# Earlier loading of the first edge-attribute groups, and a split zeroing of the node accumulator

A Trainium2 kernel in raw Bass, reviewed for correctness before it was run.

## The reference

~~~python
import numpy as np
import jax
import jax.numpy as jnp
def _softmax(x, axis=-1):
    return jax.nn.softmax(x, axis=axis)
def _gelu(x):
    return jax.nn.gelu(x, approximate=True)
def _silu(x):
    return jax.nn.silu(x)
def _sigmoid(x):
    return jax.nn.sigmoid(x)
def _layernorm(x, axis=-1, eps=1e-05):
    m = jnp.mean(x, axis=axis, keepdims=True)
    v = jnp.var(x, axis=axis, keepdims=True)
    return (x - m) / jnp.sqrt(v + eps)
def _scatter_add(tgt, idx, src, axis=0):
    return tgt.at[idx].add(src)
def _segment_sum(src, seg, n):
    return jax.ops.segment_sum(src, seg, n)
kernel_name = 'mk_gnn_preln_d2_gnn_r8_e4c010'
def setup_inputs(seed: int=0):
    np.random.seed(seed)
    _w = jnp.asarray
    def _rec_inputs():
        import jax
        import jax.numpy as jnp
        _gk = jax.random.key(seed)
        x = -8.776e-05 + 1 * jax.random.normal(jax.random.fold_in(_gk, 1), (2500, 256), jnp.float32)
        src = jax.random.randint(jax.random.fold_in(_gk, 2), (40000,), 0, 2500, jnp.int32)
        dst = jax.random.randint(jax.random.fold_in(_gk, 3), (40000,), 0, 2500, jnp.int32)
        _o = jnp.argsort(dst, stable=True)
        src = src[_o]
        dst = dst[_o]
        edge_attr_128 = -8.513e-05 + 0.999844 * jax.random.normal(jax.random.fold_in(_gk, 12), (40000, 128), jnp.float32)
        edge_attr_64 = 0.000167468 + 1.0002 * jax.random.normal(jax.random.fold_in(_gk, 13), (40000, 64), jnp.float32)
        return (x, src, dst, edge_attr_128, edge_attr_64)
    x, src, dst, edge_attr_128, edge_attr_64 = _rec_inputs()
    def _L0_gnn_setup():
        import jax, jax.numpy as jnp
        import numpy as np
        N = 2500
        E = 40000
        IN = 256
        HID = 512
        OUT = 256
        H = 4
        C1 = HID // 2 // H
        NEG_SLOPE = 0.2
        def gat_conv(x, src, dst, W, a_s, a_d, b, heads, ch):
            h = (x @ W).reshape(-1, heads, ch)
            al_s = jnp.einsum('nhc,hc->nh', h, a_s)
            al_d = jnp.einsum('nhc,hc->nh', h, a_d)
            e = jax.nn.leaky_relu(al_s[src] + al_d[dst], NEG_SLOPE)
            m = jax.ops.segment_max(e, dst, num_segments=N)
            ex = jnp.exp(e - m[dst])
            denom = jax.ops.segment_sum(ex, dst, num_segments=N)
            alpha = ex / denom[dst]
            out = jax.ops.segment_sum(alpha[:, :, None] * h[src], dst, num_segments=N)
            return out.reshape(-1, heads * ch) + b
        key = jax.random.key(seed)
        ks = jax.random.split(key, 10)
        s = 0.1
        return {'x': jax.random.normal(ks[0], (N, IN), jnp.float32), 'edge_index': jax.random.randint(ks[1], (2, E), 0, N, dtype=jnp.int64), 'W1': jax.random.normal(ks[2], (IN, H * C1), jnp.float32) * s, 'att_src1': jax.random.normal(ks[3], (H, C1), jnp.float32) * s, 'att_dst1': jax.random.normal(ks[4], (H, C1), jnp.float32) * s, 'b1': jax.random.normal(ks[5], (H * C1,), jnp.float32) * s, 'W2': jax.random.normal(ks[6], (H * C1, OUT), jnp.float32) * s, 'att_src2': jax.random.normal(ks[7], (1, OUT), jnp.float32) * s, 'att_dst2': jax.random.normal(ks[8], (1, OUT), jnp.float32) * s, 'b2': jax.random.normal(ks[9], (OUT,), jnp.float32) * s}
    _L0_gnn_all = _L0_gnn_setup()
    _L0_gnn_in = {k: v for k, v in _L0_gnn_all.items() if k in ('W1', 'att_src1', 'att_dst1', 'b1', 'W2', 'att_src2', 'att_dst2', 'b2')}
    del _L0_gnn_all
    def _L1_gnn_setup():
        import jax, jax.numpy as jnp
        import numpy as np
        N_NODES = 2500
        N_EDGES = 80000
        DIM_NODE = 256
        DIM_EDGE = 128
        N_CENTERS = 64
        DIM_HIDDEN = 128
        key = jax.random.key(seed)
        ks = jax.random.split(key, 12)
        inp = {'node_h': jax.random.normal(ks[0], (N_NODES, DIM_NODE), dtype=jnp.float32), 'edge_h': jax.random.normal(ks[1], (N_EDGES, DIM_EDGE), dtype=jnp.float32), 'dist': jax.random.normal(ks[2], (N_EDGES, N_CENTERS), dtype=jnp.float32), 'src': jax.random.randint(ks[3], (N_EDGES,), 0, N_NODES, dtype=jnp.int32), 'dst': jax.random.randint(ks[4], (N_EDGES,), 0, N_NODES, dtype=jnp.int32), 'W_node': jax.random.normal(ks[5], (DIM_NODE, DIM_HIDDEN), dtype=jnp.float32) / np.sqrt(DIM_NODE), 'b_node': jnp.zeros((DIM_HIDDEN,), dtype=jnp.float32), 'W_edge': jax.random.normal(ks[6], (DIM_EDGE, DIM_HIDDEN), dtype=jnp.float32) / np.sqrt(DIM_EDGE), 'b_edge': jnp.zeros((DIM_HIDDEN,), dtype=jnp.float32), 'W_dist': jax.random.normal(ks[7], (N_CENTERS, DIM_HIDDEN), dtype=jnp.float32) / np.sqrt(N_CENTERS), 'b_dist': jnp.zeros((DIM_HIDDEN,), dtype=jnp.float32), 'W_comb': jax.random.normal(ks[8], (2 * DIM_HIDDEN, DIM_NODE), dtype=jnp.float32) / np.sqrt(2 * DIM_HIDDEN)}
        return inp
    _L1_gnn_all = _L1_gnn_setup()
    _L1_gnn_in = {k: v for k, v in _L1_gnn_all.items() if k in ('W_node', 'b_node', 'W_edge', 'b_edge', 'W_dist', 'b_dist', 'W_comb')}
    del _L1_gnn_all
    return {'x': x, 'src': src, 'dst': dst, 'edge_attr_128': edge_attr_128, 'edge_attr_64': edge_attr_64, 'L0_gnn_W1': _L0_gnn_in['W1'], 'L0_gnn_att_src1': _L0_gnn_in['att_src1'], 'L0_gnn_att_dst1': _L0_gnn_in['att_dst1'], 'L0_gnn_b1': _L0_gnn_in['b1'], 'L0_gnn_W2': _L0_gnn_in['W2'], 'L0_gnn_att_src2': _L0_gnn_in['att_src2'], 'L0_gnn_att_dst2': _L0_gnn_in['att_dst2'], 'L0_gnn_b2': _L0_gnn_in['b2'], 'L1_gnn_W_node': _L1_gnn_in['W_node'], 'L1_gnn_b_node': _L1_gnn_in['b_node'], 'L1_gnn_W_edge': _L1_gnn_in['W_edge'], 'L1_gnn_b_edge': _L1_gnn_in['b_edge'], 'L1_gnn_W_dist': _L1_gnn_in['W_dist'], 'L1_gnn_b_dist': _L1_gnn_in['b_dist'], 'L1_gnn_W_comb': _L1_gnn_in['W_comb']}
def reference(x, src, dst, edge_attr_128, edge_attr_64, L0_gnn_W1, L0_gnn_att_src1, L0_gnn_att_dst1, L0_gnn_b1, L0_gnn_W2, L0_gnn_att_src2, L0_gnn_att_dst2, L0_gnn_b2, L1_gnn_W_node, L1_gnn_b_node, L1_gnn_W_edge, L1_gnn_b_edge, L1_gnn_W_dist, L1_gnn_b_dist, L1_gnn_W_comb):
    import jax
    import jax.numpy as jnp
    def _L0_gnn_ref(x, edge_index, W1, att_src1, att_dst1, b1, W2, att_src2, att_dst2, b2):
        import jax, jax.numpy as jnp
        import numpy as np
        N = 2500
        E = 40000
        IN = 256
        HID = 512
        OUT = 256
        H = 4
        C1 = HID // 2 // H
        NEG_SLOPE = 0.2
        def gat_conv(x, src, dst, W, a_s, a_d, b, heads, ch):
            h = (x @ W).reshape(-1, heads, ch)
            al_s = jnp.einsum('nhc,hc->nh', h, a_s)
            al_d = jnp.einsum('nhc,hc->nh', h, a_d)
            e = jax.nn.leaky_relu(al_s[src] + al_d[dst], NEG_SLOPE)
            m = jax.ops.segment_max(e, dst, num_segments=N)
            ex = jnp.exp(e - m[dst])
            denom = jax.ops.segment_sum(ex, dst, num_segments=N)
            alpha = ex / denom[dst]
            out = jax.ops.segment_sum(alpha[:, :, None] * h[src], dst, num_segments=N)
            return out.reshape(-1, heads * ch) + b
        loop = jnp.arange(N, dtype=edge_index.dtype)
        src = jnp.concatenate([edge_index[0], loop])
        dst = jnp.concatenate([edge_index[1], loop])
        h1 = jax.nn.relu(gat_conv(x, src, dst, W1, att_src1, att_dst1, b1, H, C1))
        return gat_conv(h1, src, dst, W2, att_src2, att_dst2, b2, 1, OUT)
    def _L1_gnn_ref(node_h, edge_h, dist, src, dst, W_node, b_node, W_edge, b_edge, W_dist, b_dist, W_comb):
        import jax, jax.numpy as jnp
        import numpy as np
        N_NODES = 2500
        N_EDGES = 80000
        DIM_NODE = 256
        DIM_EDGE = 128
        N_CENTERS = 64
        DIM_HIDDEN = 128
        node_proj = node_h @ W_node + b_node
        m1 = node_proj[src] * (dist @ W_dist + b_dist)
        m2 = edge_h @ W_edge + b_edge
        m = jnp.tanh(jnp.concatenate([m1, m2], axis=1) @ W_comb)
        h = jax.ops.segment_sum(m, dst, num_segments=N_NODES)
        h = h / jnp.linalg.norm(h, axis=1, keepdims=True)
        return h
    edge_index = jnp.stack([src, dst])
    h = jnp.maximum(_layernorm(x, axis=-1), 0.0)
    x = x + _L0_gnn_ref(h, edge_index, L0_gnn_W1, L0_gnn_att_src1, L0_gnn_att_dst1, L0_gnn_b1, L0_gnn_W2, L0_gnn_att_src2, L0_gnn_att_dst2, L0_gnn_b2)
    h = jnp.maximum(_layernorm(x, axis=-1), 0.0)
    x = x + _L1_gnn_ref(h, edge_attr_128, edge_attr_64, src, dst, L1_gnn_W_node, L1_gnn_b_node, L1_gnn_W_edge, L1_gnn_b_edge, L1_gnn_W_dist, L1_gnn_b_dist, L1_gnn_W_comb)
    return x
_drawn_inputs = setup_inputs
def setup_inputs(seed=0):
    import zlib
    import numpy as np
    out = dict(_drawn_inputs(seed))
    spreads = {'L1_gnn_b_node': (0.0, 0.8), 'L1_gnn_b_edge': (0.0, 1.47), 'L1_gnn_b_dist': (0.0, 0.8)}
    factors = {'L0_gnn_att_dst1': 4.672,
     'L0_gnn_att_src2': 8.0,
     'L0_gnn_att_dst2': 32.936,
     'edge_attr_128': 3.62,
     'edge_attr_64': 3.383,
     'L1_gnn_W_edge': 3.619,
     'L1_gnn_W_dist': 3.406}
    for name, (base, spread) in spreads.items():
        noise = np.random.default_rng([zlib.crc32(name.encode()), seed]).standard_normal(out[name].shape)
        drawn = base * np.exp(spread * noise) if base else spread * noise
        out[name] = jnp.asarray(drawn.astype(out[name].dtype))
    for name, factor in factors.items():
        out[name] = (out[name] * factor).astype(out[name].dtype)
    return out
~~~

## The kernel before

This version passed the check below.

Parts that the change does not touch are left out, as marked.

~~~python
from contextlib import ExitStack
import concourse.bass as bass
from concourse import mybir
FP32 = mybir.dt.float32
BF16 = mybir.dt.bfloat16
I32 = mybir.dt.int32
ALU = mybir.AluOpType
ACT = mybir.ActivationFunctionType
AX_X = mybir.AxisListType.X
P = 128
N, E = 2500, 40000
D = 256
HID = 128
DE, DC = 128, 64
NT = (N + P - 1) // P
NPAD = NT * P
NLAST = N - (NT - 1) * P
TE = 125
ET = E // TE
KR = 4
ER = ET // KR
EC = KR * TE
STEPS = ET + NT
VC = 4
VP = STEPS // VC
RING = 20
SUM_LAG = 3
LIST = 10
LOAD = 12
GROUP = 5
PER_ITER = 2 * GROUP
FIRST_PART = ET // 2
ATTRS = 2 * 2 * GROUP * 128
EARLY_A, EARLY_B = 2, 1
NOW_A, NOW_B = 34, 6
NA = 125
NB = N // NA
DIV_SHIFT = 16
DIV_MUL = -(-(1 << DIV_SHIFT) // NB)
NEG = -1.0e38
SKIP = 1 << 20
SLOPE = 0.2
EPS = 1e-5
# ... lines 44 to 55 left out
class Kernel:
    def __init__(self, nc, ctx):
        self.nc, self.ctx = nc, ctx
        self.sems = []
    def sb(self, name, shape, dt=FP32, ctx=None):
        return (ctx or self.ctx).enter_context(self.nc.sbuf_tensor(name, shape, dt))
    def ps(self, name, shape, dt=FP32, ctx=None):
        return (ctx or self.ctx).enter_context(self.nc.psum_tensor(name, shape, dt))
    def sem(self, name):
        self.sems.append(self.nc.alloc_semaphore(name=name))
# ... lines 66 to 70 left out
    def dram(self, name, shape, dt=FP32):
        return self.nc.dram_tensor(name, shape, dt).ap()
# ... lines 73 to 110 left out
class Rows:
    def __init__(self, k, name, width, early, first_column, ctx):
        self.early = [(j + 1) * RING // early - 1 for j in range(early)]
        self.slot = {s: n for n, s in enumerate(s for s in range(RING) if s not in self.early)}
# ... lines 115 to 121 left out
    def end_column(self, n):
        return self.first_column + self.columns * n
    def keep(self, k, pool, table_dram, n):
        v = n // len(self.early) * RING + self.early[n % len(self.early)]
        pool.indirect_dma_start(self.kept[:, n, :], None, table_dram,
# ... lines 127 to 443 left out
def rolled_with(eng, n, upto, body):
# ... lines 445 to 449 left out
    body(n - 1, upto >= n)
def step_list(eng, regs, table, i, n):
    eng.load(regs, table[0:1, bass.ds(i, 1), 0:len(regs)].rearrange("a i s -> a (i s)"))
    return [eng.snap(r, min_val=0, max_val=n - 1) for r in regs]
def load_weights(k, block, tmp, bank, x, w1, att_s1, att_d1, b1, w2, att_s2, att_d2, b2, w_node, b_node, w_edge, b_edge,
                 w_dist, b_dist, w_comb):
    nc = k.nc
    H, C = att_s1.shape
# ... lines 458 to 477 left out
    def _(act):
# ... lines 479 to 483 left out
        act.dma_start(k.b2[:, :], everywhere(b2, D)).then_inc(loaded, 16)
        act.dma_start(k.bn[:, :], everywhere(b_node, HID)).then_inc(loaded, 16)
        act.dma_start(k.w_dist[DC:DC + 1, :], b_dist.rearrange("(a n) -> a n", a=1)).then_inc(loaded, 16)
        act.dma_start(be[:, :], b_edge.rearrange("(n a) -> n a", a=1)).then_inc(loaded, 16)
        act.dma_start(k.w1[:, :, 0:D], w1.rearrange("(c p) n -> p c n", p=P)).then_inc(loaded, 16)
        act.dma_start(k.w2[:, :, 0:D], w2.rearrange("(c p) n -> p c n", p=P)).then_inc(loaded, 16)
        act.dma_start(k.wn[:, :, :], w_node.rearrange("(c p) n -> p c n", p=P)).then_inc(loaded, 16)
        act.dma_start(k.w_comb1[:, :], w_comb[0:HID, :]).then_inc(loaded, 16)
        act.dma_start(wc2[:, :], w_comb[HID:2 * HID, :]).then_inc(loaded, 16)
        act.dma_start(we[:, :], w_edge).then_inc(loaded, 16)
        act.dma_start(k.w_dist[0:DC, :], w_dist).then_inc(loaded, 16)
        act.wait_ge(preset, 1)
        act.dma_start(k.x[:, 0:NT - 1, :], x[0:(NT - 1) * P, :].rearrange("(i p) c -> p i c", p=P)).then_inc(loaded, 16)
        act.dma_start(k.x[0:NLAST, NT - 1, :], x[(NT - 1) * P:N, :]).then_inc(loaded, 16)
# ... lines 498 to 506 left out
    def _(dve):
        link = chain(dve, dve_chain)
        links.append(link)
        dve.memset(k.x[:, NT - 1, :], 0.0).then_inc(preset, 1)
        link(dve.memset(k.bias3[:, :], 0.0))
        dve.memset(k.ones3[:, :], 1.0)
# ... lines 513 to 535 left out
def project_nodes(k, name, block, tmp, x_in, sums_in, w, heads, table, table_dram, alpha, bias=None,
# ... lines 537 to 563 left out
    CH = 5
# ... lines 565 to 605 left out
    def _(pool):
        for i in range(NT if heads else 0):
            pool.wait_ge(out_ready, i + 1)
            pool.indirect_dma_start(k.spread[heads], bass.IndirectOffsetOnAxis(ap=k.start_at[:, i:i + 1], axis=0),
                                    alpha[:, i, :], None, bounds_check=E - 1,
                                    oob_is_err=False).then_inc(spread_out, 16)
    @block.sync
    def _(sp):
        view = table_dram.rearrange("(i p) c -> p i c", p=P)
        for i in range(0, NT, CH):
            sp.wait_ge(out_ready, i + CH)
            sp.dma_start(view[:, i:i + CH, :], table[:, i:i + CH, :]).then_inc(stored, 16)
        if heads:
            sp.dma_start(k.alpha_dram[heads].rearrange("(i p) c -> p i c", p=P),
                         alpha[:, :, :]).then_inc(stored, 16)
        sp.wait_ge(stored, 16 * (NT // CH + (1 if heads else 0)))
    @block.scalar
    def _(act):
# ... lines 624 to 651 left out
    def _(pe):
# ... lines 653 to 665 left out
        def body(it):
            for s in range(2):
                v = 2 * it + s
                if not isinstance(v, int) or v + 1 < NT:
                    turn(v + 1, 1 - s)
                project(v, s)
        rolled(pe, NT // 2, body)
    @block.vector
    def _(dve):
        link = links[0]
        def keep(v, s):
            dve.wait_ge(projected, v + 1)
            tile = bass.ds(v, 1)
            to = table[:, tile, :].rearrange("p a c -> p (a c)")
            if heads:
                dve.tensor_copy(to.rearrange("p (h c) -> p h c", h=heads)[:, :, D // heads], ones[:, :])
                dve.tensor_copy(to.rearrange("p (h c) -> p h c", h=heads)[:, :, 0:D // heads],
                                ps_o[s][:, 0:D].rearrange("p (h c) -> p h c", h=heads))
                dve.tensor_copy(alpha[:, tile, :].rearrange("p a c -> p (a c)"),
                                ps_o[s][:, D:D + 2 * heads]).then_inc(out_ready, 1)
            else:
                dve.tensor_tensor(to, ps_o[s][:, :], bias[:, :], ALU.add).then_inc(out_ready, 1)
        def scale(v, s):
            at_least(dve, h_turned, v - 1)
            tile = bass.ds(v, 1)
            sums = x_in[:, tile, :].rearrange("p a (h c) -> p (a h) c", h=sums_in)[:, :, 0:D // sums_in]
            dve.tensor_tensor(h[:, s, :].rearrange("p (h c) -> p h c", h=sums_in), sums,
                              bcast(inv[:, tile, :], [[1, sums_in], [0, D // sums_in]]), ALU.mult
                              ).then_inc(h_ready, 1)
        if not norm:
            link(dve.reciprocal(inv[:, :, :], x_in.rearrange("p i (h c) -> p i h c", h=sums_in)[:, :, :, D // sums_in]))
            scale(0, 0)
            scale(1, 1)
        def body(it):
            for s in range(2):
                v = 2 * it + s
                if not norm and (not isinstance(v, int) or v + 2 < NT):
                    scale(v + 2, s)
                if alongside:
                    alongside(dve, v)
                keep(v, s)
        rolled(dve, NT // 2, body)
def edge_weights(k, name, H, alpha, table, step_ex, table_dram, rows, kept_now, spread_out):
    nc = k.nc
    W = 2 * H
    G = 400 // (H * NB)
    groups = ET // G
    PICKS = 4
    alpha_dram = k.alpha_dram[H]
    spread = k.spread[H]
    max_rev = k.dram(name + "max_rev", [E, H])
    ex_rows = k.dram(name + "ex_rows", [ET, H * TE])
    outer = ExitStack()
    with outer:
        as_t = k.sb(name + "as_t", [TE, ET, H], FP32, outer)
        turns = k.sb(name + "turns", [P, 2, H * EC], FP32, outer)
        sparse = turns[0:ER, :, :].rearrange("p a n -> p (a n)").rearrange("p (j c) -> p j c", c=W)
        first = k.sb(name + "first", [ER, W], FP32, outer)
        first_in = k.sem(name + "first_in")
        sparse_in = k.sem(name + "sparse_in")
        inner = ExitStack()
        with inner:
            parts = k.sb(name + "parts", [NA, 3, H, NB], BF16, inner)
            room = k.x[:, 0:NT - 1, :].rearrange("p i c -> p (i c)")
            used = PICKS * G * H * NB
            picked = room[0:TE, 0:used].rearrange("p (s g h b) -> p s g h b", s=PICKS, g=G, h=H)
            tab = room[0:NA, used:used + NB * W].rearrange("p (b w) -> p b w", w=W)
            rest = room[0:NA, used + NB * W:used + NB * W + H * NB].rearrange("p (h b) -> p h b", h=H)
            staged = k.sb(name + "staged", [NA, PICKS, G * TE + P - TE], BF16, inner)
            ps = [k.ps(f"{name}pick{i}", [P, G, H, NB], FP32, inner) for i in range(PICKS)]
# ... lines 736 to 745 left out
            def _(sp):
                sp.dma_start(tab[:, :, :], alpha_dram[0:N, :].rearrange("(a b) h -> a b h", b=NB)).then_inc(tab_in, 16)
                sp.wait_ge(spread_out, 16 * NT)
                sp.dma_start(sparse, spread.rearrange("(p j) c -> p j c", j=EC)).then_inc(sparse_in, 16)
            @block.vector
# ... lines 751 to 791 left out
            def _(pool):
# ... lines 793 to 796 left out
                for s, n in rows.slot.items():
                    pool.indirect_dma_start(rows.ring[:, n, :], None, table_dram,
                                            bass.IndirectOffsetOnAxis(ap=k.step_src[:, s:s + 1], axis=0)
                                            ).then_inc(rows.ring_ready[n], 16)
                for n in range(kept_now):
                    read = -(-rows.end_column(n + 1) // (G * TE))
# ... lines 803 to 809 left out
            def _(pe):
                pe.wait_ge(split, 6)
                pe.wait_ge(ends_preset, 1)
                def body(it):
                    for s in range(PICKS):
                        g = PICKS * it + s
                        if H > 1:
                            pe.wait_ge(staged_ready, g + 1)
                        else:
                            pe.wait_ge((staged_ready, staged_odd)[s % 2], PICKS // 2 * it + s // 2 + 1)
                        at_least(pe, masked, g + 1 - PICKS)
# ... lines 821 to 827 left out
        F = turns[0:ER, 0, :].rearrange("p (h j) -> p h j", h=H)
# ... lines 829 to 845 left out
        rev_ready, fwd_ready, rev_used, fwd_used = sem("rev_ready"), sem("fwd_ready"), sem("rev_used"), sem("fwd_used")
        local_ready, turned, turned_used = sem("local_ready"), sem("turned"), sem("turned_used")
        local_f_ready, turned_f, turned_f_used = sem("local_f_ready"), sem("turned_f"), sem("turned_f_used")
        max_ready, max_out, max_in, max_preset = sem("max_ready"), sem("max_out"), sem("max_in"), sem("max_preset")
        self_ready, self_done, score_ready, ex_ready = (sem("self_ready"), sem("self_done"), sem("score_ready"),
                                                        sem("ex_ready"))
        ex_preset, ex_out, ex_in, ex_turned, dve_chain = (sem("ex_preset"), sem("ex_out"), sem("ex_in"),
                                                          sem("ex_turned"), sem("chain"))
        ex_used = sem("ex_used")
        block = tmp.enter_context(nc.Block())
        @block.sync
        def _(sp):
            sp.wait_ge(max_ready, 1)
            sp.dma_start(max_rev.rearrange("(p j) h -> p j h", j=EC), max_rows[:, :, :]).then_inc(max_out, 16)
            sp.wait_ge(ex_ready, 1)
            to = ex_rows.rearrange("(p c) (h q) -> p h c q", c=KR, h=H)
            for h in range(H):
                sp.dma_start(to[:, h], ex[:, h, :].rearrange("p (c q) -> p c q", c=KR)).then_inc(ex_out, 16)
        @block.gpsimd
        def _(pool):
            for n in range(kept_now, rows.n):
                rows.keep(k, pool, table_dram, n)
            pool.wait_ge(max_preset, 1)
            pool.wait_ge(max_out, 16)
            for i in range(NT):
                pool.indirect_dma_start(node_max[:, i, :], None, max_rev,
                                        bass.IndirectOffsetOnAxis(ap=k.start_rev[:, i:i + 1], axis=0),
                                        bounds_check=E - 1, oob_is_err=False).then_inc(max_in, 16)
            pool.wait_ge(ex_preset, 1)
            pool.wait_ge(ex_out, 16 * H)
            for c in range(VC):
                pool.indirect_dma_start(ex_v[:, c, :, :].rearrange("p h q -> p (h q)"), None, ex_rows,
                                        bass.IndirectOffsetOnAxis(ap=k.step_tile_p[:, c:c + 1], axis=0),
                                        bounds_check=ET - 1, oob_is_err=False).then_inc(ex_in, 16)
        @block.scalar
        def _(act):
            act.wait_ge(score_ready, 1)
# ... lines 883 to 923 left out
        def _(dve):
# ... lines 925 to 980 left out
            link(dve.tensor_tensor(score[:, :, :], score[:, :, :], F[:, :, :], ALU.subtract))
            dve.sem_inc(score_ready, 1)
            dve.memset(ex_v, 0.0).then_inc(ex_preset, 1)
            dve.wait_ge(max_in, 16 * NT)
            link(dve.tensor_tensor(node_max[:, :, :], node_max[:, :, :], alpha[:, :, 0:H], ALU.max))
            dve.tensor_tensor(self_e[:, :, :], alpha[:, :, 0:H], alpha[:, :, H:W], ALU.add)
            link(dve.tensor_tensor(node_max[:, :, :], node_max[:, :, :], alpha[:, :, H:W], ALU.add))
            dve.scalar_tensor_tensor(node_max[:, :, :], node_max[:, :, :], SLOPE, node_max[:, :, :], ALU.mult, ALU.max)
            link(dve.scalar_tensor_tensor(self_e[:, :, :], self_e[:, :, :], SLOPE, self_e[:, :, :], ALU.mult, ALU.max))
            dve.tensor_tensor(self_e[:, :, :], self_e[:, :, :], node_max[:, :, :], ALU.subtract).then_inc(self_ready, 1)
            dve.wait_ge(self_done, 1)
            for h in range(H):
                loop = table[:, :, h * (D // H + 1):(h + 1) * (D // H + 1)]
                dve.tensor_tensor(loop, loop, bcast(self_x[:, :, h], [[H, NT], [0, D // H + 1]]), ALU.mult)
            for h in range(H):
                dve.wait_ge(ex_turned, h + 1)
                last = dve.tensor_copy(step_ex[:, :, h], fwd[h][0:TE, 0:STEPS])
            last.then_inc(ex_used, 1)
def sum_messages(k, name, H, table_dram, acc, step_ex, rows, first_tile, tiles):
    nc = k.nc
    cols = D + H
    SUMS = 4
    LAST = STEPS - 1
    AHEAD = 8
    iters = tiles // PER_ITER
    tmp = ExitStack()
    with tmp:
        def sb(n, shape, dt=FP32):
            return k.sb(name + n, shape, dt, tmp)
        def sem(n):
            return k.sem(name + n)
        idx = sb("idx", [TE, RING], I32)
        onehot = sb("onehot", [TE, SUMS, P])
        msg = sb("msg", [TE, SUMS, cols]) if H > 1 else None
        ps = [k.ps(f"{name}sum{i}", [P, cols], FP32, tmp) for i in range(SUMS)]
        words = ATTRS
        room = (k.x[0:TE, 0:NT - 1, :].rearrange("p i c -> p (i c)")[:, 0:words] if first_tile == 0 else
                k.onehot_a[0:TE, 0:2 * words].bitcast(FP32))
        attrs = room.rearrange("p (g n t c) -> p g n t c", g=2, n=2, t=GROUP)
        attrs_t = sb("attrs_t", [DE, 2, 2, P])
        parts = sb("parts", [P, 2, GROUP, D + HID])
        ps_t = [k.ps(f"{name}turn{i}", [DE, 2, P], FP32, tmp) for i in range(2)]
        ps_p = [k.ps(f"{name}part{i}", [P, D + HID], FP32, tmp) for i in range(2)]
        idx_ready = sem("idx_ready")
        msg_ready = sem("msg_ready")
        gathers_begun = sem("gathers_begun")
        summed = sem("summed_step")
        added = sem("added")
        preset = sem("preset")
        preset_zero = sem("preset_zero")
        x_in = sem("x_in")
        attrs_in = [sem(f"attrs_in{g}") for g in range(2)]
        turned = sem("turned")
        turned_out = sem("turned_out")
        parts_made = sem("parts_made")
        parts_ready = sem("parts_ready")
        parts_out = [sem(f"parts_out{g}") for g in range(2)]
        block = tmp.enter_context(nc.Block())
        def wait_rows(eng, it, s):
            if s in rows.slot:
                eng.wait_ge(rows.ring_ready[rows.slot[s]], 16 * it + 16)
            elif isinstance(it, int) and it == 0:
                eng.wait_ge(rows.kept_ready, 16 * rows.n)
        @block.sync
        def _(sp):
            def load(n, g):
                at_least(sp, turned, GROUP * (n - 1))
                at = bass.ds((first_tile + GROUP * n) * TE, GROUP * TE)
                sp.dma_start(attrs[:, g, 0, :, :], k.ea[at, :].rearrange("(t p) c -> p t c", p=TE)
                             ).then_inc(attrs_in[g], 16)
                sp.dma_start(attrs[:, g, 1, :, 0:DC], k.ed[at, :].rearrange("(t p) c -> p t c", p=TE)
                             ).then_inc(attrs_in[g], 16)
            def store(n, g):
                sp.wait_ge(parts_ready, GROUP * (n + 1))
                at = bass.ds((first_tile + GROUP * n) * P, GROUP * P)
                sp.dma_start(k.parts_dram[at, :].rearrange("(t p) c -> p t c", p=P),
                             parts[:, g, :, :]).then_inc(parts_out[g], 16)
            sp.wait_ge(preset, 3)
            load(0, 0)
            load(1, 1)
            if first_tile > 0:
                sp.dma_start(k.x[:, 0:NT - 1, :], k.x_dram[0:(NT - 1) * P, :].rearrange("(i p) c -> p i c", p=P)
                             ).then_inc(x_in, 16)
            def body(it):
                for g in range(2):
                    n = 2 * it + g
                    store(n, g)
                    if not isinstance(n, int) or n + 2 < 2 * iters:
                        load(n + 2, g)
                if first_tile == 0 and (not isinstance(it, int) or it > 0):
                    restore(it)
            def restore(it, done=k.a_again):
                sp.wait_ge(msg_ready, RING * it)
                n = len(rows.early) * rows.columns
                load_a(k, sp, (it - 1) * n, n).then_inc(done, 16)
            rolled(sp, iters, body)
            if first_tile == 0:
                for it in range(iters, STEPS // RING):
                    restore(it)
                restore(STEPS // RING, k.a_last)
            for g in range(2):
                sp.wait_ge(parts_out[g], 16 * iters)
            if first_tile > 0:
                sp.wait_ge(x_in, 16)
        @block.scalar
        def _(act):
            def index(v, s, landed):
                act.wait_ge(rows.ring_ready[rows.slot[s]], landed)
                act.activation(idx[:, s:s + 1], k.step_src[:, bass.ds(v, 1)], ACT.Copy).then_inc(idx_ready, 1)
            def copy_turned(u, j):
                act.wait_ge(turned, u + 1)
                at_least(act, parts_made, u - 1)
                act.activation(attrs_t[:, j % 2, :, 0:TE], ps_t[j % 2][:, :, 0:TE], ACT.Copy).then_inc(turned_out, 1)
            def copy_parts(u, j, it):
                act.wait_ge(parts_made, u + 1)
                if j % GROUP == 0:
                    at_least(act, parts_out[j // GROUP], 16 * it)
                act.activation(parts[:, j // GROUP, j % GROUP, :], ps_p[j % 2][:, :], ACT.Copy).then_inc(parts_ready, 1)
            for s in range(AHEAD):
                if s in rows.slot:
                    index(RING + s, s, 16)
            def body(it, with_tiles):
                for s in range(RING):
                    v = RING * it + s
                    to = (s + AHEAD) % RING
                    if to in rows.slot and (not isinstance(v, int) or v + AHEAD + RING <= LAST):
                        index(v + AHEAD + RING, to, 16 * it + 16 * (1 + (s + AHEAD) // RING))
                    u, j = PER_ITER * it + s // 2, s // 2
# ... lines 1109 to 1114 left out
                body(it, True)
            for it in range(min(iters, STEPS // RING - 2), STEPS // RING):
                body(it, it < iters)
        @block.gpsimd
        def _(pool):
            with pool.Fori(1, STEPS // RING) as it:
                for s, n in rows.slot.items():
                    v = RING * it + s
                    pool.wait_ge(idx_ready, len(rows.slot) * (it - 1) + n + 1)
                    pool.wait_ge(msg_ready if H > 1 else summed, v + 1 - RING)
                    pool.sem_inc(gathers_begun, 1)
                    pool.indirect_dma_start(rows.ring[:, n, :], None, table_dram,
                                            bass.IndirectOffsetOnAxis(ap=idx[:, s:s + 1], axis=0)
                                            ).then_inc(rows.ring_ready[n], 16)
        @block.tensor
        def _(pe):
            pe.wait_ge(preset, 3)
            def turn(u, j, it):
                pe.wait_ge(attrs_in[j // GROUP], 32 * it + 32)
                at_least(pe, turned_out, u - 1)
                for n in range(2):
                    last = pe.transpose(ps_t[j % 2][:, n, 0:TE], attrs[:, j // GROUP, n, j % GROUP, :],
                                        k.ident[0:TE, 0:TE])
                last.then_inc(turned, 1)
            def products(u, j):
                pe.wait_ge(turned_out, u + 1)
                at_least(pe, parts_ready, u - 1)
                ea_t, ed_t = attrs_t[:, j % 2, 0, :], attrs_t[0:DC + 1, j % 2, 1, :]
                pe.matmul(ps_p[j % 2][:, 0:D], k.ones3[:, :], k.bias3[:, :], start=True, stop=False)
                pe.matmul(ps_p[j % 2][:, 0:D], ea_t, k.w_edge_comb[:, :], start=False, stop=True)
                pe.matmul(ps_p[j % 2][:, D:D + HID], ed_t, k.w_dist[:, :], start=True, stop=True
                          ).then_inc(parts_made, 1)
            def body(it, with_tiles):
                for s in range(RING):
                    v, b = RING * it + s, s % SUMS
                    u, j = PER_ITER * it + s // 2, s // 2
                    if with_tiles and s % 2 == 0:
# ... lines 1152 to 1155 left out
                    at_least(pe, added, v + 1 - SUMS)
                    pe.matmul(ps[b][:, :], onehot[:, b, :], msg[:, b, :] if H > 1 else rows.of(it, s),
                              start=True, stop=True).then_inc(summed, 1)
                    if with_tiles and s % 2 == 1:
# ... lines 1160 to 1162 left out
        def _(dve):
            regs = [dve.alloc_register(f"{name}tile{s}") for s in range(LIST)]
            for n in range(2):
                dve.memset(attrs[:, n, 1, :, DC:], 0.0).then_inc(preset_zero, 1)
            dve.wait_ge(preset_zero, 2)
            dve.memset(attrs[:, 0, 1, :, DC:DC + 1], 1.0).then_inc(preset, 1)
            dve.memset(attrs[:, 1, 1, :, DC:DC + 1], 1.0).then_inc(preset, 1)
            dve.memset(attrs_t[:, :, :, TE:], 0.0).then_inc(preset, 1)
            def add(v, b, at):
                dve.wait_ge(summed, v + 1)
                at_least(dve, added, v)
                to = acc[:, at, :].rearrange("p a c -> p (a c)")
                dve.tensor_tensor(to, ps[b][:, :], to, ALU.add).then_inc(added, 1)
            def body(it):
                for s in range(RING):
# ... lines 1178 to 1188 left out
                    else:
                        dve.tensor_scalar(onehot[:, b, :], k.iota_n[0:TE, :], k.step_dst[:, step],
                                          step_ex[:, step, :].rearrange("p a c -> p (a c)"), ALU.is_equal,
                                          ALU.mult).then_inc(msg_ready, 1)
                    if not isinstance(v, int) or v >= SUM_LAG:
                        add(v - SUM_LAG, (s - SUM_LAG) % SUMS, bass.ds(before[s % LIST], 1))
                    if first_tile > 0 and isinstance(v, int) and v >= STEPS - NT:
                        i = v - (STEPS - NT)
                        dve.wait_ge(x_in, 16)
# ... lines 1198 to 1200 left out
            for v in range(STEPS - SUM_LAG, STEPS):
                add(v, v % SUMS, bass.ds(before[v + SUM_LAG - STEPS], 1))
def compare_again(k, restored):
    n = restored // NT
    loads = STEPS // RING
    def share(dve, v):
        if isinstance(v, int) and v == 0:
            dve.wait_ge(k.a_again, 16 * (loads - 1))
        if isinstance(v, int) and v > 1:
            dve.wait_ge(k.a_last, 16)
        part = k.onehot_a[:, bass.ds(v * n, n)]
        dve.tensor_scalar(part, part, k.part_f[0:NA, :], None, ALU.is_equal)
    return share
def attention_layer(k, name, H, x_in, sums_in, w, first_tile, tiles, early, kept_now, inputs=None,
# ... lines 1215 to 1218 left out
    with outer:
        table = k.nodes[:, :, 0:width]
        alpha = k.sb(name + "alpha", [P, NT, 2 * H], FP32, outer)
        table_dram = k.dram(name + "table_dram", [NPAD, width])
        spread_out = k.sem(name + "spread_out")
        tmp = ExitStack()
        with tmp:
            block = tmp.enter_context(nc.Block())
            finish_edges, masks = None, alongside
            if inputs:
                bank = k.ps("prep_bank", [P, 512], FP32, tmp)
                src, dst, x, *weights = inputs
                fold_weights = load_weights(k, block, tmp, bank, x, *weights)
                finish_edges, masks = prepare_edges(k, block, tmp, bank, src, dst)
                fold_weights()
            project_nodes(k, name + "p_", block, tmp, x_in, sums_in, w, H, table, table_dram, alpha,
                          spread_out=spread_out, between=finish_edges, alongside=masks)
        step_ex = k.sb(name + "step_ex", [TE, STEPS, H], FP32, outer)
        rows = Rows(k, name, width, early, 0 if inputs else 2 * ATTRS, outer)
        edge_weights(k, name + "w_", H, alpha, table, step_ex, table_dram, rows, kept_now, spread_out)
        sum_messages(k, name + "s_", H, table_dram, table, step_ex, rows, first_tile, tiles)
        k.free_sems()
def edge_network(k, table_dram, out):
    nc = k.nc
    acc = k.nodes[:, :, 0:D]
    LAST = STEPS - 1
    AHEAD = 8
    MSGS = 4
    FEW = 5
    tmp = ExitStack()
    with tmp:
        def sb(name, shape, dt=FP32):
            return k.sb("e_" + name, shape, dt, tmp)
        def sem(name):
            return k.sem("e_" + name)
        idx = sb("idx", [TE, RING], I32)
        node = sb("node", [TE, RING, HID])
        parts = sb("parts", [P, RING, D + HID])
        gated = sb("gated", [TE, 4, HID])
        gated_t = sb("gated_t", [HID, 2, TE])
        z = sb("z", [TE, 2, D])
        onehot = sb("onehot", [TE, MSGS, P])
        msg = sb("msg", [TE, MSGS, D])
        square = parts[:, :, :].rearrange("p s c -> p (s c)")[:, 0:NT * D].rearrange("p (i c) -> p i c", c=D)
        norm = sb("norm", [P, NT])
        ps_t = [k.ps(f"e_turn{i}", [HID, P], FP32, tmp) for i in range(2)]
        ps_z = [k.ps(f"e_z{i}", [TE, D], FP32, tmp) for i in range(2)]
        ps_s = [k.ps(f"e_sum{i}", [P, D], FP32, tmp) for i in range(4)]
# ... lines 1267 to 1321 left out
        def _(act):
            def index(v, s, landed):
                at_least(act, node_in[s], landed)
                act.activation(idx[:, s:s + 1], k.step_src[:, bass.ds(v, 1)], ACT.Copy).then_inc(idx_ready, 1)
            def copy_turned(v, s):
                act.wait_ge(turned, v + 1)
# ... lines 1328 to 1354 left out
            for i in range(0, NT, FEW):
                act.wait_ge(added, STEPS)
                act.activation(square[:, i:i + FEW, :], acc[:, i:i + FEW, :], ACT.Square).then_inc(square_ready, 1)
            act.wait_ge(squared, 1)
            act.activation(norm[:, :], norm[:, :], ACT.Sqrt).then_inc(rooted, 1)
        @block.tensor
        def _(pe):
# ... lines 1362 to 1377 left out
            def body(it):
                for s in range(RING):
                    v = RING * it + s
                    if not isinstance(v, int) or v + 1 <= LAST:
                        turn(v + 1, s + 1, it)
                    combine(v, s)
                    if not isinstance(v, int) or v >= 2:
                        scatter(v - 2, (s - 2) % RING, it if s >= 2 else it - 1)
            rolled(pe, STEPS // RING, body, 2)
            scatter(LAST - 1, RING - 2, STEPS // RING - 1)
            scatter(LAST, RING - 1, STEPS // RING - 1)
        @block.vector
        def _(dve):
            link = chain(dve, dve_chain)
            regs = [dve.alloc_register(f"e_tile{s}") for s in range(LIST)]
            def gate(v, s, it):
# ... lines 1394 to 1397 left out
                at_least(dve, turned, v - 2)
                dve.tensor_tensor(gated[:, g:g + 2, :], node[:, r:r + 2, :], parts[0:TE, r:r + 2, D:D + HID],
                                  ALU.mult).then_inc(gated_ready, 1)
            def add_part(v, s):
                dve.wait_ge(combined, v + 1)
                at_least(dve, msg_ready, v - 1)
                dve.tensor_tensor(z[:, s % 2, :], ps_z[s % 2][:, :], parts[0:TE, s % RING, 0:D],
                                  ALU.add).then_inc(z_ready, 1)
            def place(v, s):
                b = s % MSGS
                at_least(dve, summed, v + 2 - MSGS)
                dve.tensor_tensor(onehot[:, b:b + 2, :], bcast(k.iota_n[0:TE, :], [[0, 2], [1, P]]),
                                  bcast(k.step_dst[:, bass.ds(v, 2)], [[1, 2], [0, P]]),
                                  ALU.is_equal).then_inc(onehot_ready, 1)
            def add(v, s, at):
                dve.wait_ge(summed, v + 1)
                at_least(dve, added, v)
                to = acc[:, at, :].rearrange("p a c -> p (a c)")
                dve.tensor_tensor(to, ps_s[s % MSGS][:, :], to, ALU.add).then_inc(added, 1)
            gate(0, 0, 0)
            link(dve.memset(acc, 0.0))
            def body(it):
                for s in range(RING):
                    if s % LIST == 0:
                        before = step_list(dve, regs, k.node_tile_before, RING // LIST * it + s // LIST, NT)
                    v = RING * it + s
                    if s % 2 == 0 and (not isinstance(v, int) or v + 2 <= LAST):
                        gate(v + 2, s + 2, it + (s + 2) // RING)
                    add_part(v, s)
                    if s % 2 == 0:
                        place(v, s)
                    if not isinstance(v, int) or v >= SUM_LAG:
                        add(v - SUM_LAG, (s - SUM_LAG) % RING, bass.ds(before[s % LIST], 1))
            rolled(dve, STEPS // RING, body, 2)
            before = step_list(dve, regs[0:SUM_LAG], k.node_tile_before, STEPS // LIST, NT)
            for v in range(STEPS - SUM_LAG, STEPS):
                add(v, v % RING, bass.ds(before[v + SUM_LAG - STEPS], 1))
            dve.wait_ge(added, STEPS)
            for i in range(0, NT, FEW):
# ... lines 1437 to 1442 left out
            for i in range(NT):
                dve.scalar_tensor_tensor(k.x[:, i, :], acc[:, i, :], norm[:, i:i + 1], k.x[:, i, :], ALU.mult,
                                         ALU.add).then_inc(done, 1)
def graph_kernel(nc, x, src, dst, edge_attr_128, edge_attr_64, w1, att_s1, att_d1, b1, w2, att_s2, att_d2, b2,
                 w_node, b_node, w_edge, b_edge, w_dist, b_dist, w_comb, out):
    with ExitStack() as ctx:
        k = Kernel(nc, ctx)
        k.alpha_dram = {4: k.dram("alpha4", [NPAD, 8]), 1: k.dram("alpha1", [NPAD, 2])}
        node_dram = k.dram("node_dram", [NPAD, HID])
        keep_for_all(k)
        inputs = (src, dst, x, w1, att_s1, att_d1, b1, w2, att_s2, att_d2, b2, w_node, b_node, w_edge, b_edge,
                  w_dist, b_dist, w_comb)
        k.ea, k.ed, k.x_dram = edge_attr_128, edge_attr_64, x
        k.parts_dram = k.dram("parts_dram", [ET * P, D + HID])
        k.a_again, k.a_last = nc.alloc_semaphore(name="a_again"), nc.alloc_semaphore(name="a_last")
        restored = EARLY_A * STEPS // RING * 2 * (D + 4)
        attention_layer(k, "a", 4, k.x, 0, k.w1, 0, FIRST_PART, EARLY_A, NOW_A, inputs)
        attention_layer(k, "b", 1, k.nodes, 4, k.w2, FIRST_PART, ET - FIRST_PART, EARLY_B, NOW_B,
                        alongside=compare_again(k, restored))
        tmp = ExitStack()
# ... lines 1463 to 1466 left out
_INS = ['x', 'src', 'dst', 'edge_attr_128', 'edge_attr_64'] + ['L0_gnn_' + n for n in (
    'W1', 'att_src1', 'att_dst1', 'b1', 'W2', 'att_src2', 'att_dst2', 'b2')] + ['L1_gnn_' + n for n in (
        'W_node', 'b_node', 'W_edge', 'b_edge', 'W_dist', 'b_dist', 'W_comb')]
def kernel(**inputs):
# ... lines 1471 to 1476 left out
    for name in _INS:
        a = _np.ascontiguousarray(inputs[name])
        arrays[f"in_{name}_dram"] = a
        args.append(nc.dram_tensor(f"in_{name}_dram", a.shape, _mybir.dt.from_np(a.dtype), kind="ExternalInput").ap())
    out = nc.dram_tensor("out_0_dram", (N, D), _mybir.dt.float32, kind="ExternalOutput").ap()
# ... lines 1482 to 1485 left out
~~~

## The change

The first two groups of edge attributes are now requested at the end of the edge-weight phase instead of at the start of message summing, so that the transposes find their data already in SBUF. A small `Attributes` class owns the buffer, its two semaphores and the load, and both phases share it. In the first layer the buffer moves to the tail of `k.x`. The zeroing of the edge network's accumulator is also split: the upper columns are cleared at the end of the node projection, and only the lower half is cleared before the first gate.

~~~diff
--- before.py
+++ after.py
@@ -704,9 +704,11 @@
                 if alongside:
                     alongside(dve, v)
                 keep(v, s)
         rolled(dve, NT // 2, body)
-def edge_weights(k, name, H, alpha, table, step_ex, table_dram, rows, kept_now, spread_out):
+        if not heads:
+            dve.memset(k.nodes[:, :, HID:D], 0.0)
+def edge_weights(k, name, H, alpha, table, step_ex, table_dram, rows, kept_now, spread_out, attributes):
     nc = k.nc
     W = 2 * H
     G = 400 // (H * NB)
     groups = ET // G
@@ -860,8 +862,10 @@
             sp.wait_ge(ex_ready, 1)
             to = ex_rows.rearrange("(p c) (h q) -> p h c q", c=KR, h=H)
             for h in range(H):
                 sp.dma_start(to[:, h], ex[:, h, :].rearrange("p (c q) -> p c q", c=KR)).then_inc(ex_out, 16)
+            for g in range(2):
+                attributes.load(k, sp, g, g)
         @block.gpsimd
         def _(pool):
             for n in range(kept_now, rows.n):
                 rows.keep(k, pool, table_dram, n)
@@ -995,9 +999,22 @@
             for h in range(H):
                 dve.wait_ge(ex_turned, h + 1)
                 last = dve.tensor_copy(step_ex[:, :, h], fwd[h][0:TE, 0:STEPS])
             last.then_inc(ex_used, 1)
-def sum_messages(k, name, H, table_dram, acc, step_ex, rows, first_tile, tiles):
+class Attributes:
+    def __init__(self, k, name, first_tile):
+        self.first_tile = first_tile
+        room = (k.x[0:TE, 0:NT - 1, :].rearrange("p i c -> p (i c)")[:, (NT - 1) * D - ATTRS:] if first_tile == 0
+                else k.onehot_a[0:TE, 0:2 * ATTRS].bitcast(FP32))
+        self.sb = room.rearrange("p (g n t c) -> p g n t c", g=2, n=2, t=GROUP)
+        self.ready = [k.sem(f"{name}attrs_in{g}") for g in range(2)]
+    def load(self, k, sp, n, g):
+        at = bass.ds((self.first_tile + GROUP * n) * TE, GROUP * TE)
+        sp.dma_start(self.sb[:, g, 0, :, :], k.ea[at, :].rearrange("(t p) c -> p t c", p=TE)
+                     ).then_inc(self.ready[g], 16)
+        sp.dma_start(self.sb[:, g, 1, :, 0:DC], k.ed[at, :].rearrange("(t p) c -> p t c", p=TE)
+                     ).then_inc(self.ready[g], 16)
+def sum_messages(k, name, H, table_dram, acc, step_ex, rows, attributes, first_tile, tiles):
     nc = k.nc
     cols = D + H
     SUMS = 4
     LAST = STEPS - 1
@@ -1012,12 +1029,9 @@
         idx = sb("idx", [TE, RING], I32)
         onehot = sb("onehot", [TE, SUMS, P])
         msg = sb("msg", [TE, SUMS, cols]) if H > 1 else None
         ps = [k.ps(f"{name}sum{i}", [P, cols], FP32, tmp) for i in range(SUMS)]
-        words = ATTRS
-        room = (k.x[0:TE, 0:NT - 1, :].rearrange("p i c -> p (i c)")[:, 0:words] if first_tile == 0 else
-                k.onehot_a[0:TE, 0:2 * words].bitcast(FP32))
-        attrs = room.rearrange("p (g n t c) -> p g n t c", g=2, n=2, t=GROUP)
+        attrs = attributes.sb
         attrs_t = sb("attrs_t", [DE, 2, 2, P])
         parts = sb("parts", [P, 2, GROUP, D + HID])
         ps_t = [k.ps(f"{name}turn{i}", [DE, 2, P], FP32, tmp) for i in range(2)]
         ps_p = [k.ps(f"{name}part{i}", [P, D + HID], FP32, tmp) for i in range(2)]
@@ -1028,9 +1042,8 @@
         added = sem("added")
         preset = sem("preset")
         preset_zero = sem("preset_zero")
         x_in = sem("x_in")
-        attrs_in = [sem(f"attrs_in{g}") for g in range(2)]
         turned = sem("turned")
         turned_out = sem("turned_out")
         parts_made = sem("parts_made")
         parts_ready = sem("parts_ready")
@@ -1044,21 +1057,14 @@
         @block.sync
         def _(sp):
             def load(n, g):
                 at_least(sp, turned, GROUP * (n - 1))
-                at = bass.ds((first_tile + GROUP * n) * TE, GROUP * TE)
-                sp.dma_start(attrs[:, g, 0, :, :], k.ea[at, :].rearrange("(t p) c -> p t c", p=TE)
-                             ).then_inc(attrs_in[g], 16)
-                sp.dma_start(attrs[:, g, 1, :, 0:DC], k.ed[at, :].rearrange("(t p) c -> p t c", p=TE)
-                             ).then_inc(attrs_in[g], 16)
+                attributes.load(k, sp, n, g)
             def store(n, g):
                 sp.wait_ge(parts_ready, GROUP * (n + 1))
                 at = bass.ds((first_tile + GROUP * n) * P, GROUP * P)
                 sp.dma_start(k.parts_dram[at, :].rearrange("(t p) c -> p t c", p=P),
                              parts[:, g, :, :]).then_inc(parts_out[g], 16)
-            sp.wait_ge(preset, 3)
-            load(0, 0)
-            load(1, 1)
             if first_tile > 0:
                 sp.dma_start(k.x[:, 0:NT - 1, :], k.x_dram[0:(NT - 1) * P, :].rearrange("(i p) c -> p i c", p=P)
                              ).then_inc(x_in, 16)
             def body(it):
@@ -1129,9 +1135,9 @@
         @block.tensor
         def _(pe):
             pe.wait_ge(preset, 3)
             def turn(u, j, it):
-                pe.wait_ge(attrs_in[j // GROUP], 32 * it + 32)
+                pe.wait_ge(attributes.ready[j // GROUP], 32 * it + 32)
                 at_least(pe, turned_out, u - 1)
                 for n in range(2):
                     last = pe.transpose(ps_t[j % 2][:, n, 0:TE], attrs[:, j // GROUP, n, j % GROUP, :],
                                         k.ident[0:TE, 0:TE])
@@ -1234,10 +1240,11 @@
             project_nodes(k, name + "p_", block, tmp, x_in, sums_in, w, H, table, table_dram, alpha,
                           spread_out=spread_out, between=finish_edges, alongside=masks)
         step_ex = k.sb(name + "step_ex", [TE, STEPS, H], FP32, outer)
         rows = Rows(k, name, width, early, 0 if inputs else 2 * ATTRS, outer)
-        edge_weights(k, name + "w_", H, alpha, table, step_ex, table_dram, rows, kept_now, spread_out)
-        sum_messages(k, name + "s_", H, table_dram, table, step_ex, rows, first_tile, tiles)
+        attributes = Attributes(k, name, first_tile)
+        edge_weights(k, name + "w_", H, alpha, table, step_ex, table_dram, rows, kept_now, spread_out, attributes)
+        sum_messages(k, name + "s_", H, table_dram, table, step_ex, rows, attributes, first_tile, tiles)
         k.free_sems()
 def edge_network(k, table_dram, out):
     nc = k.nc
     acc = k.nodes[:, :, 0:D]
@@ -1413,10 +1420,10 @@
                 dve.wait_ge(summed, v + 1)
                 at_least(dve, added, v)
                 to = acc[:, at, :].rearrange("p a c -> p (a c)")
                 dve.tensor_tensor(to, ps_s[s % MSGS][:, :], to, ALU.add).then_inc(added, 1)
+            link(dve.memset(acc[:, :, 0:HID], 0.0))
             gate(0, 0, 0)
-            link(dve.memset(acc, 0.0))
             def body(it):
                 for s in range(RING):
                     if s % LIST == 0:
                         before = step_list(dve, regs, k.node_tile_before, RING // LIST * it + s // LIST, NT)
~~~

## The check

The check is the build for the chip, then a run in the instruction-level simulator with its race detector on. The run must end, and the outputs must be finite and agree with the reference within bounds. The ways it can end:

A. it passes
B. a data race: two accesses to the same memory (SBUF, PSUM or DRAM) that nothing orders, a PSUM bank conflict among them
C. a semaphore race: a wait that different increments can meet, or an increment or clear that is not ordered with a wait and can change what the wait sees
D. deadlock or hang: instructions wait on each other for ever, whether the build finds the cycle, the simulator stops, or the run times out
E. NaN or inf turns up in an output or on the way
F. wrong values: finite, but they differ from the reference by more than the check allows
G. a read of memory that was never written or still holds another tile's data, or an access out of bounds
H. the build refuses the kernel: no space, an operand or instruction that the hardware rules do not allow, or a check of the builder such as low-precision accumulation
I. the chip stops the program with an error

## The review, before the run

**Attribute buffer, first layer.** The room is now `[:, (NT - 1) * D - ATTRS:]` of `k.x`.
- ATTRS is 2·2·5·128 = 2560 and (NT-1)·D is 4864, so it covers words 2304 to 4863. The rearrange to (2, 2, 5, 128) fits exactly, and tile NT-1 is untouched.
- The pick phase uses `used` = 4·5·4·20 = 1600 words, then 160 for `tab` and 80 for `rest`, ending at 1840. That is below 2304, and it belongs to the inner block, which has already ended.
- The node projection that read `k.x` ended a block earlier.

**Attribute buffer, second layer.** The first 5120 bf16 columns of `onehot_a` are read by the pick phase in the inner block. The load is issued in the following block, after `ex_ready`. `rows.keep`, running alongside it, writes from column `2 * ATTRS` = 5120 upward, so the two are disjoint.

**Lost wait on `preset`.** SP no longer waits for the three presets.
- The DMA writes `[:, g, 1, :, 0:DC]` and all of `[:, g, 0]`; the memsets write `[:, n, 1, :, DC:]`. The bytes interleave but never coincide.
- The older code already leaves interleaved column ranges unlinked, for example the `loop` multiplies over h. A detector that compared only bounding ranges would probably have objected to those.
- PE still has `pe.wait_ge(preset, 3)` and the ready wait before a transpose, so all 128 columns are written before they are read.

**Semaphore counts.** Each `ready[g]` receives 32 from the early load and 32 per later load. PE waits for `32 * it + 32`.
- A refill for n+2 waits for `turned` ≥ GROUP·(n+1), so the previous group has been consumed. For n = 0 and 1 the old `at_least` bound was not positive, so nothing is lost.
- The semaphores are created before `edge_weights` and freed by `k.free_sems()` after `sum_messages`. `rows.ring_ready` already crosses the same block boundary. The number of semaphores is unchanged.

**SP order.** The loads come last in SP's program, after the `ex` stores that Pool waits for, so they hold up nothing. With the preset wait gone, the second layer reloads `k.x` immediately; the pick scratch there ended with an earlier block.

**Accumulator halves.** `HID:D` plus `0:HID` covers all of `acc`.
- The upper memset follows the last `keep`, which waits for `projected` = NT. Every tile's normalisation input, including the old sums, has therefore been consumed.
- The SP store may still be reading the projected table. That table is HID wide and appears to occupy the lower half of `k.nodes`, so the bytes are disjoint. This call site is not shown.
- The upper memset carries no increment. The block boundary separates it from the edge network, and the linked lower memset follows it on the same in-order engine before any `add`.
- The lower half is cleared only after SP has waited for all of `stored` in the previous block. Putting this clear before `gate(0, 0, 0)` removes no needed order, since the gathers read DRAM.

**Build and numerics.** `words` and `attrs_in` have no visible remaining use. SBUF and PSUM allocation does not grow. Arithmetic and summation order are unchanged.

**Least trusted place.** The omitted scratch declarations of the second `edge_weights` block. If live scratch such as `ex` lay in `k.x` beyond word 2304, the early load would race with its store. `ex_v` needs VC·H·TE = 2000 words on 85 partitions, which matches one half of `turns` exactly, so it probably lives there. Moving the room to the tail also leaves 2304 words clear for anything at the front. No visible line puts live data in the tail.

Chances: A 0.80, B 0.09, C 0.01, D 0.02, E 0.01, F 0.03, G 0.02, H 0.02, I 0.00.

Forecast: A

## The result

The version passed the check.

## Why

The version before the change passed, and so did this one. No run with a part left out is shown, so the reasons come from the code.

**First-layer room.** `[:, (NT - 1) * D - ATTRS:]` covers words 2304 to 4863 of each `k.x` row, because ATTRS = 2560 and 19·256 = 4864.
- The pick scratch ends at word 1840 (1600 + 160 + 80) and lies in the inner block.
- The early load is issued in the following block, after `sp.wait_ge(ex_ready, 1)`. Both place and time separate the two.

**Second-layer room.** Here the load overwrites the first 5120 bf16 columns of `k.onehot_a`.
- The pick phase uses that array, so time makes this safe, not place: the load comes in the following block, after `ex_ready`. The same two loads issued at the start of the inner block could meet the pick phase's reads of it (the reading lines are left out; not run).
- Kept rows begin at `2 * ATTRS`, which is exactly where the room ends.

**Load against presets.** SP no longer waits for `preset`. What is left is disjointness.
- The loads fill `[:, g, 0]` and `[:, g, 1, :, 0:DC]`; the memsets fill `DC:`. A memset over the whole second plane would race with the early load (not run).
- PE needs both parts and waits for both, at `pe.wait_ge(preset, 3)` and `pe.wait_ge(attributes.ready[j // GROUP], 32 * it + 32)`.

**Counts.** Each load adds 32 to one semaphore.
- With 160 tiles a layer, `iters` is 16, so each semaphore ends at 16·32 = 512. PE's last wait is 32·15 + 32 = 512.
- A refill waits for `turned` to reach GROUP·(n-1), so the group it replaces has been landed and transposed. Two generations never share a count.
- Had `load(0, 0)` and `load(1, 1)` also stayed in `sum_messages`, each semaphore would stand 32 too high. PE's wait on the second trip could then pass before the refill landed (not run).

**Accumulator.** `memset(k.nodes[:, :, HID:D], 0.0)` follows the rolled loop of `keep`, whose last `dve.wait_ge(projected, v + 1)` asks for all NT tiles. By then the normalised input has gone through PE.
- The lower half is cleared in the next block, after SP waited for `stored`. Together the two ranges cover all D columns.
- Clearing the upper half ahead of the `stat` loop could have zeroed sums not yet normalised (not run).
- Placing the lower memset before `gate(0, 0, 0)` is harmless, since in its shown lines `gate` reads `node` and `parts` and writes `gated`, none of them `acc`.

**Not settled.** The scratch declarations of the second `edge_weights` block and the call of `project_nodes` for the edge network are left out. That no live scratch sits in the tail of `k.x`, and that the projected table stays clear of columns HID to D, agrees with the pass but cannot be read off a line.

## On a chip

The DMA page says that transfers below 512 B make the DMA engine read, modify and write, and the `k.ed` load writes runs of 64 fp32 values (256 B) next to bytes that a memset, no longer ordered with it, may be writing. The page does not say whether that covers bytes outside the run, so a simulator pass leaves it open. Whether the early load gains time on a chip is shown by nothing here.

## The review in hindsight

The forecast was right. The deciding step was to replace the removed `sp.wait_ge(preset, 3)` by two separate questions: whether loads and memsets share bytes (they meet at DC and do not), and whether the reader still waits for both (PE does).

The count of 32 per load against `32 * it + 32` closed the other likely fault, a semaphore that starts too high. The review stopped there without adding up the totals, which come to 512 on both sides.

It rightly named the omitted scratch of the second `edge_weights` block as the least trusted place. Its match of 2000 words for `ex_v` with one half of `turns` is an agreement in size only, offered as "probably", and the pass does not prove that placement.

For the upper memset the block boundary is the argument that counts. The added remark about "the same in-order engine" rests on the linked lower memset that it names, not on program order: the VectorE page shows a read-after-write between consecutive Vector instructions going stale without a semaphore, and says that a semaphore or one intervening Vector instruction removes this.

## What to carry to other kernels

When a load is moved into an earlier phase, list everything that phase still reads or writes in the destination, and find the boundary, the wait or the address range that separates each from the load. When a wait is deleted, ask what it ordered, and check both that the bytes are disjoint and that the final reader waits for every producer. Recount a moved semaphore over all trips, because a leftover increment can let a later wait pass early.
